# Startup of the decoder-layer kernel: state-space input loads split over separate semaphores and two DMA queues, and the first tensor-engine work reordered

A Trainium2 kernel in raw Bass, reviewed for correctness before it was run.

## The reference

~~~python
import numpy as np
import jax
import jax.numpy as jnp
def _softmax(x, axis=-1):
    return jax.nn.softmax(x, axis=axis)
def _gelu(x):
    return jax.nn.gelu(x, approximate=True)
def _silu(x):
    return jax.nn.silu(x)
def _sigmoid(x):
    return jax.nn.sigmoid(x)
def _layernorm(x, axis=-1, eps=1e-05):
    m = jnp.mean(x, axis=axis, keepdims=True)
    v = jnp.var(x, axis=axis, keepdims=True)
    return (x - m) / jnp.sqrt(v + eps)
def _scatter_add(tgt, idx, src, axis=0):
    return tgt.at[idx].add(src)
def _segment_sum(src, seg, n):
    return jax.ops.segment_sum(src, seg, n)
kernel_name = 'mk_decoder_preln_d1_seqx_r8_4970b2'
def setup_inputs(seed: int=0):
    np.random.seed(seed)
    _w = jnp.asarray
    def _rec_inputs():
        import jax
        import jax.numpy as jnp
        _rk = jax.random.key(seed)
        x = 4.136e-05 + 0.9999 * jax.random.normal(jax.random.fold_in(_rk, 1), (4, 256, 256), jnp.float32)
        _lenS = 256 - jax.random.randint(jax.random.fold_in(_rk, 7), (4,), 0, max(1, 256 // 4) + 1, jnp.int32)
        _lenS2 = 256 - jax.random.randint(jax.random.fold_in(_rk, 8), (4,), 0, max(1, 256 // 4) + 1, jnp.int32)
        _ctx_1024P = jax.random.normal(jax.random.fold_in(_rk, 11), (4, 16, 128), jnp.float32)
        _ctx_1024c = jax.random.dirichlet(jax.random.fold_in(_rk, 511), 0.3 * jnp.ones((16,), jnp.float32), (4, 256))
        _ctx_1024t = jnp.einsum('bsk,bkd->bsd', _ctx_1024c, _ctx_1024P)
        _ctx_1024t = _ctx_1024t * jax.lax.rsqrt(jnp.mean(jnp.square(_ctx_1024t)) + 1e-12) * 0.953939
        ctx_1024 = -0.000292821 + 1.00034 * (_ctx_1024t + 0.3 * jax.random.normal(jax.random.fold_in(_rk, 611), (4, 256, 128), jnp.float32))
        return (x, ctx_1024)
    x, ctx_1024 = _rec_inputs()
    def _L0_attn_setup():
        import jax, jax.numpy as jnp
        import numpy as np
        B, S, HID = (1, 256, 256)
        H, KVH, HD = (32, 8, 64)
        THETA = 10000.0
        def _rotate_half(x):
            x1, x2 = jnp.split(x, 2, axis=-1)
            return jnp.concatenate([-x2, x1], axis=-1)
        def _rope_cos_sin(seq_len, head_dim, theta, dtype):
            inv_freq = 1.0 / theta ** (jnp.arange(0, head_dim, 2, dtype=jnp.float32) / head_dim)
            pos = jnp.arange(seq_len, dtype=jnp.float32)
            freqs = pos[:, None] * inv_freq[None, :]
            emb = jnp.concatenate([freqs, freqs], axis=-1)
            return (jnp.cos(emb).astype(dtype), jnp.sin(emb).astype(dtype))
        key = jax.random.key(seed)
        k0, k1, k2, k3, k4 = jax.random.split(key, 5)
        w = lambda k, shape: jax.random.normal(k, shape, dtype=jnp.float32) * 0.02
        return {'hidden_states': jax.random.normal(k0, (B, S, HID), dtype=jnp.float32), 'Wq': w(k1, (H * HD, HID)), 'Wk': w(k2, (KVH * HD, HID)), 'Wv': w(k3, (KVH * HD, HID)), 'Wo': w(k4, (HID, H * HD))}
    _L0_attn_all = _L0_attn_setup()
    _L0_attn_in = {k: v for k, v in _L0_attn_all.items() if k in ('Wq', 'Wk', 'Wv', 'Wo')}
    del _L0_attn_all
    def _L0_xattn_setup():
        import jax, jax.numpy as jnp
        import numpy as np
        import math
        B, L, DM = (2, 256, 128)
        DS, DC, EXP = (16, 4, 2)
        DI = EXP * DM
        DR = math.ceil(DM / 16)
        DT_MIN, DT_MAX, DT_FLOOR = (0.001, 0.1, 0.0001)
        def _ssm_forward(hidden_states, z, in_proj_w, conv_w, conv_b, x_proj_w, dt_proj_w, dt_proj_b, A_log, D):
            b = hidden_states.shape[0]
            x = jnp.einsum('ed,bld->bel', in_proj_w, hidden_states)
            xp = jnp.pad(x, ((0, 0), (0, 0), (DC - 1, 0)))
            xc = jax.lax.conv_general_dilated(xp, conv_w[:, None, :], window_strides=(1,), padding='VALID', dimension_numbers=('NCH', 'OIH', 'NCH'), feature_group_count=DI)
            u = jax.nn.silu(xc + conv_b[None, :, None])
            x_dbl = jnp.einsum('ke,bel->bkl', x_proj_w, u)
            dt_lo = x_dbl[:, :DR]
            Bm = x_dbl[:, DR:DR + DS]
            Cm = x_dbl[:, DR + DS:]
            delta = jax.nn.softplus(jnp.einsum('er,brl->bel', dt_proj_w, dt_lo) + dt_proj_b[None, :, None])
            A = -jnp.exp(A_log)
            def step(state, xs):
                d_t, B_t, C_t, u_t = xs
                dA = jnp.exp(d_t[..., None] * A)
                state = state * dA + (d_t * u_t)[..., None] * B_t[:, None, :]
                y_t = jnp.einsum('ben,bn->be', state, C_t)
                return (state, y_t)
            xs = (jnp.moveaxis(delta, -1, 0), jnp.moveaxis(Bm, -1, 0), jnp.moveaxis(Cm, -1, 0), jnp.moveaxis(u, -1, 0))
            state0 = jnp.zeros((b, DI, DS), delta.dtype)
            _, ys = jax.lax.scan(step, state0, xs)
            y = jnp.moveaxis(ys, 0, -1)
            y = y + D[None, :, None] * u
            y = y * jax.nn.silu(z)
            return jnp.swapaxes(y, 1, 2)
        key = jax.random.key(seed)
        ks = jax.random.split(key, 8)
        hidden_states = jax.random.normal(ks[0], (B, L, DM), jnp.float32)
        z = jax.random.normal(ks[1], (B, DI, L), jnp.float32)
        in_proj_w = jax.random.normal(ks[2], (DI, DM), jnp.float32) * DM ** (-0.5)
        conv_w = jax.random.normal(ks[3], (DI, DC), jnp.float32) * DC ** (-0.5)
        conv_b = jnp.zeros((DI,), jnp.float32)
        x_proj_w = jax.random.normal(ks[4], (DR + 2 * DS, DI), jnp.float32) * DI ** (-0.5)
        dt_std = DR ** (-0.5)
        dt_proj_w = jax.random.uniform(ks[5], (DI, DR), jnp.float32, -dt_std, dt_std)
        dt = jnp.exp(jax.random.uniform(ks[6], (DI,), jnp.float32) * (math.log(DT_MAX) - math.log(DT_MIN)) + math.log(DT_MIN))
        dt = jnp.clip(dt, DT_FLOOR)
        dt_proj_b = dt + jnp.log(-jnp.expm1(-dt))
        A_log = jnp.log(jnp.broadcast_to(jnp.arange(1, DS + 1, dtype=jnp.float32), (DI, DS)))
        D = jnp.ones((DI,), jnp.float32)
        return dict(hidden_states=hidden_states, z=z, in_proj_w=in_proj_w, conv_w=conv_w, conv_b=conv_b, x_proj_w=x_proj_w, dt_proj_w=dt_proj_w, dt_proj_b=dt_proj_b, A_log=A_log, D=D)
    _L0_xattn_all = _L0_xattn_setup()
    _L0_xattn_in = {k: v for k, v in _L0_xattn_all.items() if k in ('in_proj_w', 'conv_w', 'conv_b', 'x_proj_w', 'dt_proj_w', 'dt_proj_b', 'A_log', 'D')}
    del _L0_xattn_all
    def _L0_ffn_setup():
        import jax, jax.numpy as jnp
        import numpy as np
        DIM = 256
        HID = 704
        ZERO_POINT = 128.0
        def _qlinear(x, wq, scale):
            W = (wq.astype(jnp.float32) - ZERO_POINT) * scale[:, None]
            return jnp.einsum('bsd,hd->bsh', x, W)
        key = jax.random.key(seed)
        ks = jax.random.split(key, 7)
        B, S = (4, 256)
        sg = jax.random.uniform(ks[1], (HID,)) * (0.02 / np.sqrt(DIM)) + 0.0001
        su = jax.random.uniform(ks[3], (HID,)) * (0.02 / np.sqrt(DIM)) + 0.0001
        sd = jax.random.uniform(ks[5], (DIM,)) * (0.02 / np.sqrt(HID)) + 0.0001
        return {'x': jax.random.normal(ks[0], (B, S, DIM), dtype=jnp.float32), 'wq_gate': jax.random.randint(ks[2], (HID, DIM), 0, 32, dtype=jnp.int32), 's_gate': sg, 'wq_up': jax.random.randint(ks[4], (HID, DIM), 0, 32, dtype=jnp.int32), 's_up': su, 'wq_down': jax.random.randint(ks[6], (DIM, HID), 0, 32, dtype=jnp.int32), 's_down': sd}
    _L0_ffn_all = _L0_ffn_setup()
    _L0_ffn_in = {k: v for k, v in _L0_ffn_all.items() if k in ('wq_gate', 's_gate', 'wq_up', 's_up', 'wq_down', 's_down')}
    del _L0_ffn_all
    return {'x': x, 'ctx_1024': ctx_1024, 'L0_attn_Wq': _L0_attn_in['Wq'], 'L0_attn_Wk': _L0_attn_in['Wk'], 'L0_attn_Wv': _L0_attn_in['Wv'], 'L0_attn_Wo': _L0_attn_in['Wo'], 'L0_xattn_in_proj_w': _L0_xattn_in['in_proj_w'], 'L0_xattn_conv_w': _L0_xattn_in['conv_w'], 'L0_xattn_conv_b': _L0_xattn_in['conv_b'], 'L0_xattn_x_proj_w': _L0_xattn_in['x_proj_w'], 'L0_xattn_dt_proj_w': _L0_xattn_in['dt_proj_w'], 'L0_xattn_dt_proj_b': _L0_xattn_in['dt_proj_b'], 'L0_xattn_A_log': _L0_xattn_in['A_log'], 'L0_xattn_D': _L0_xattn_in['D'], 'L0_ffn_wq_gate': _L0_ffn_in['wq_gate'], 'L0_ffn_s_gate': _L0_ffn_in['s_gate'], 'L0_ffn_wq_up': _L0_ffn_in['wq_up'], 'L0_ffn_s_up': _L0_ffn_in['s_up'], 'L0_ffn_wq_down': _L0_ffn_in['wq_down'], 'L0_ffn_s_down': _L0_ffn_in['s_down']}
def reference(x, ctx_1024, L0_attn_Wq, L0_attn_Wk, L0_attn_Wv, L0_attn_Wo, L0_xattn_in_proj_w, L0_xattn_conv_w, L0_xattn_conv_b, L0_xattn_x_proj_w, L0_xattn_dt_proj_w, L0_xattn_dt_proj_b, L0_xattn_A_log, L0_xattn_D, L0_ffn_wq_gate, L0_ffn_s_gate, L0_ffn_wq_up, L0_ffn_s_up, L0_ffn_wq_down, L0_ffn_s_down):
    import jax
    import jax.numpy as jnp
    def _L0_attn_ref(hidden_states, Wq, Wk, Wv, Wo):
        import jax, jax.numpy as jnp
        import numpy as np
        B, S, HID = (1, 256, 256)
        H, KVH, HD = (32, 8, 64)
        THETA = 10000.0
        def _rotate_half(x):
            x1, x2 = jnp.split(x, 2, axis=-1)
            return jnp.concatenate([-x2, x1], axis=-1)
        def _rope_cos_sin(seq_len, head_dim, theta, dtype):
            inv_freq = 1.0 / theta ** (jnp.arange(0, head_dim, 2, dtype=jnp.float32) / head_dim)
            pos = jnp.arange(seq_len, dtype=jnp.float32)
            freqs = pos[:, None] * inv_freq[None, :]
            emb = jnp.concatenate([freqs, freqs], axis=-1)
            return (jnp.cos(emb).astype(dtype), jnp.sin(emb).astype(dtype))
        b, s, _ = hidden_states.shape
        dtype = hidden_states.dtype
        q = (hidden_states @ Wq.T).reshape(b, s, H, HD).transpose(0, 2, 1, 3)
        k = (hidden_states @ Wk.T).reshape(b, s, KVH, HD).transpose(0, 2, 1, 3)
        v = (hidden_states @ Wv.T).reshape(b, s, KVH, HD).transpose(0, 2, 1, 3)
        cos, sin = _rope_cos_sin(s, HD, THETA, dtype)
        apply_rope = lambda x: x * cos + _rotate_half(x) * sin
        q = apply_rope(q)
        k = apply_rope(k)
        groups = H // KVH
        k = jnp.repeat(k, groups, axis=1)
        v = jnp.repeat(v, groups, axis=1)
        scale = 1.0 / jnp.sqrt(jnp.asarray(HD, dtype=dtype))
        logits = jnp.einsum('bhqd,bhkd->bhqk', q, k) * scale
        causal = jnp.tril(jnp.ones((s, s), dtype=bool))
        logits = jnp.where(causal, logits, jnp.finfo(dtype).min)
        attn = jax.nn.softmax(logits, axis=-1)
        out = jnp.einsum('bhqk,bhkd->bhqd', attn, v)
        out = out.transpose(0, 2, 1, 3).reshape(b, s, H * HD)
        return out @ Wo.T
    def _L0_xattn_ref(hidden_states, z, in_proj_w, conv_w, conv_b, x_proj_w, dt_proj_w, dt_proj_b, A_log, D):
        import jax, jax.numpy as jnp
        import numpy as np
        import math
        B, L, DM = (2, 256, 128)
        DS, DC, EXP = (16, 4, 2)
        DI = EXP * DM
        DR = math.ceil(DM / 16)
        DT_MIN, DT_MAX, DT_FLOOR = (0.001, 0.1, 0.0001)
        def _ssm_forward(hidden_states, z, in_proj_w, conv_w, conv_b, x_proj_w, dt_proj_w, dt_proj_b, A_log, D):
            b = hidden_states.shape[0]
            x = jnp.einsum('ed,bld->bel', in_proj_w, hidden_states)
            xp = jnp.pad(x, ((0, 0), (0, 0), (DC - 1, 0)))
            xc = jax.lax.conv_general_dilated(xp, conv_w[:, None, :], window_strides=(1,), padding='VALID', dimension_numbers=('NCH', 'OIH', 'NCH'), feature_group_count=DI)
            u = jax.nn.silu(xc + conv_b[None, :, None])
            x_dbl = jnp.einsum('ke,bel->bkl', x_proj_w, u)
            dt_lo = x_dbl[:, :DR]
            Bm = x_dbl[:, DR:DR + DS]
            Cm = x_dbl[:, DR + DS:]
            delta = jax.nn.softplus(jnp.einsum('er,brl->bel', dt_proj_w, dt_lo) + dt_proj_b[None, :, None])
            A = -jnp.exp(A_log)
            def step(state, xs):
                d_t, B_t, C_t, u_t = xs
                dA = jnp.exp(d_t[..., None] * A)
                state = state * dA + (d_t * u_t)[..., None] * B_t[:, None, :]
                y_t = jnp.einsum('ben,bn->be', state, C_t)
                return (state, y_t)
            xs = (jnp.moveaxis(delta, -1, 0), jnp.moveaxis(Bm, -1, 0), jnp.moveaxis(Cm, -1, 0), jnp.moveaxis(u, -1, 0))
            state0 = jnp.zeros((b, DI, DS), delta.dtype)
            _, ys = jax.lax.scan(step, state0, xs)
            y = jnp.moveaxis(ys, 0, -1)
            y = y + D[None, :, None] * u
            y = y * jax.nn.silu(z)
            return jnp.swapaxes(y, 1, 2)
        return _ssm_forward(hidden_states, z, in_proj_w, conv_w, conv_b, x_proj_w, dt_proj_w, dt_proj_b, A_log, D)
    def _L0_ffn_ref(x, wq_gate, s_gate, wq_up, s_up, wq_down, s_down):
        import jax, jax.numpy as jnp
        import numpy as np
        DIM = 256
        HID = 704
        ZERO_POINT = 128.0
        def _qlinear(x, wq, scale):
            W = (wq.astype(jnp.float32) - ZERO_POINT) * scale[:, None]
            return jnp.einsum('bsd,hd->bsh', x, W)
        gate = _qlinear(x, wq_gate, s_gate)
        gate = jax.nn.silu(gate)
        up = _qlinear(x, wq_up, s_up)
        return _qlinear(gate * up, wq_down, s_down)
    x = x + _L0_attn_ref(_layernorm(x, axis=-1), L0_attn_Wq, L0_attn_Wk, L0_attn_Wv, L0_attn_Wo)
    x = x + _L0_xattn_ref(ctx_1024, _layernorm(x, axis=-1), L0_xattn_in_proj_w, L0_xattn_conv_w, L0_xattn_conv_b, L0_xattn_x_proj_w, L0_xattn_dt_proj_w, L0_xattn_dt_proj_b, L0_xattn_A_log, L0_xattn_D)
    x = x + _L0_ffn_ref(_layernorm(x, axis=-1), L0_ffn_wq_gate, L0_ffn_s_gate, L0_ffn_wq_up, L0_ffn_s_up, L0_ffn_wq_down, L0_ffn_s_down)
    return x
_drawn_inputs = setup_inputs
def setup_inputs(seed=0):
    import zlib
    import numpy as np
    out = dict(_drawn_inputs(seed))
    spreads = {'L0_xattn_conv_b': (0.0, 0.1), 'L0_xattn_D': (1.0, 0.2)}
    factors = {'L0_attn_Wq': 8.0,
     'L0_attn_Wk': 8.0,
     'L0_xattn_dt_proj_w': 6.223,
     'L0_ffn_s_gate': 8.0,
     'L0_ffn_s_up': 8.0,
     'L0_ffn_s_down': 8.0}
    for name, (base, spread) in spreads.items():
        noise = np.random.default_rng([zlib.crc32(name.encode()), seed]).standard_normal(out[name].shape)
        drawn = base * np.exp(spread * noise) if base else spread * noise
        out[name] = jnp.asarray(drawn.astype(out[name].dtype))
    for name, factor in factors.items():
        out[name] = (out[name] * factor).astype(out[name].dtype)
    return out
~~~

## The kernel before

This version passed the check below.

Parts that the change does not touch are left out, as marked.

~~~python
from contextlib import ExitStack
import numpy as np
import concourse.bass as bass
from concourse import mybir
F32 = mybir.dt.float32
BF16 = mybir.dt.bfloat16
I32 = mybir.dt.int32
ALU = mybir.AluOpType
ACT = mybir.ActivationFunctionType
AX = mybir.AxisListType
P = 128
B, S, HID = 4, 256, 256
H, KVH, HD = 32, 8, 64
GRP = H // KVH
TB = S // P
KT = HID // P
UNITS = B * KVH
ROT = (GRP + 1) * HD
QKC = ROT + HD
GC = (GRP + 2) * HD
NS = 16
DM = 128
DI = 256
EB = DI // P
DC = 4
DR = 8
XR = DR + 2 * NS
L = B * S
HF = 704
HT = -(-HF // P)
HP = [min(P, HF - P * i) for i in range(HT)]
EPS = 1e-5
ZERO_POINT = 128.0
MASKED = -3.0e38
LAG = 4
LAST_SCANS = [1, 2, 2, 2, 2, 2, 1, 0]
NPAR = DC + 3 + NS
def decoder_layer(nc, x, ctx_t, wqkv_t, wo_t, cos_t, sin_t, inproj_t, ssm_par, xproj_t, dtproj_t,
                  wgate_t, wup_t, wdown_t, s_gate, s_up, s_down, bc_scratch, out):
    ctx = ExitStack()
    with ctx:
        def sb(name, shape, dt=F32):
            return ctx.enter_context(nc.sbuf_tensor(name, shape, dt))
        def sem(name):
            return ctx.enter_context(nc.semaphore(name))
# ... lines 46 to 84 left out
        attn_t = sb("attn_t", [P, H // 2, S])
        par = sb("par", [P, EB, NPAR])
        a_neg = sb("a_neg", [P, EB, NS])
        a_exp = sb("a_exp", [P, EB, NS])
        inproj = sb("inproj", [P, DI])
        xproj = sb("xproj", [P, EB, XR])
        dtproj = sb("dtproj", [DR, DI])
        delta = sb("delta", [P, EB, L])
        du = sb("du", [P, EB, L])
        y = sb("y", [P, EB, L])
        decay = sb("decay", [P, 2, L])
        state = sb("state", [P, 2, L])
        bc = sb("bc", [P, 2, 2, L])
        ctxs = bc[:, 0, 0, :]
        u_s = bc[:, 1, :, :]
        conv_in = attn_t[:].rearrange("p a s -> p (a s)")[:, 0:EB * B * (S + DC - 1)].rearrange(
            "p (e b s) -> p e b s", e=EB, b=B)
        xdbl = attn_t[:].rearrange("p a s -> p (a s)")[0:XR, 3 * L:4 * L]
        flat_n = qkn[:].rearrange("p r t n -> p (r t n)")
        flat_t = qkt[:].rearrange("p r k s -> p (r k s)")
        sz = flat_n[:, 0:TB * HID].rearrange("p (t n) -> p t n", t=TB)
        gz = flat_n[:, TB * HID:2 * TB * HID].rearrange("p (t n) -> p t n", t=TB)
        xh2 = flat_t[:, 0:TB * HID].rearrange("p (t n) -> p t n", t=TB)
        xh2_t = flat_t[:, TB * HID:2 * TB * HID].rearrange("p (k n) -> p k n", k=KT)
        gate = ropec[:].rearrange("p t n -> p (t n)")[:, 0:2 * S].rearrange("p (r s) -> p r s", r=2)
        hid_t = prob1[:].rearrange("p a b s -> p (a b s)")[:, 0:HT * S].rearrange(
            "p (h s) -> p h s", h=HT)
        ps_s = ctx.enter_context(nc.psum_tensor("ps_s", [P, 3, 512], F32))
        ps_r = ctx.enter_context(nc.psum_tensor("ps_r", [P, 2, 512], F32))
        ps_p = ctx.enter_context(nc.psum_tensor("ps_p", [P, 2, 512], F32))
        ps_o = ctx.enter_context(nc.psum_tensor("ps_o", [P, 512], F32))
        x_in, ssm_in, wqkv_in, tab_in, wo_in, ffn_in = (
            sem(n) for n in ("x_in", "ssm_in", "wqkv_in", "tab_in", "wo_in", "ffn_in"))
        wqkv_in2 = sem("wqkv_in2")
        bc_out, bc_in0, bc_in1, out_done = (sem(n) for n in ("bc_out", "bc_in0", "bc_in1", "out_done"))
        bc_in = [bc_in0, bc_in1]
        consts = sem("consts")
        ln_stat, ln_rstd, ln_x = sem("ln_stat"), sem("ln_rstd"), sem("ln_x")
        xt_ps, xt_sb, xt_ready = sem("xt_ps"), sem("xt_sb"), sem("xt_ready")
        v_chain, p_chain = sem("v_chain"), sem("p_chain")
        inp_ps, inp_sb, u_done = sem("inp_ps"), sem("inp_sb"), sem("u_done")
        conv_done0, conv_done1 = sem("conv_done0"), sem("conv_done1")
        xdbl_ps, xdbl_sb, dt_ps, dt_v = sem("xdbl_ps"), sem("xdbl_sb"), sem("dt_ps"), sem("dt_v")
        sp_e, sp_w, sp_l, a_done = sem("sp_e"), sem("sp_w"), sem("sp_l"), sem("a_done")
        sp_c = sem("sp_c")
        ssm_ready = sem("ssm_ready")
        proj_done = sem("proj_done")
        qkt_done = sem("qkt_done")
        score_done = sem("score_done")
        even_done = sem("even_done")
        pt_done = sem("pt_done")
        pv_done = sem("pv_done")
        wo_done = sem("wo_done")
        rope_mul = sem("rope_mul")
        v_copied = sem("v_copied")
        nmax_done = sem("nmax_done")
        rinv_done = sem("rinv_done")
        pt_dve = sem("pt_dve")
        pt_act = sem("pt_act")
        qkt_copied = sem("qkt_copied")
        exp_done = sem("exp_done")
        attn_copied = sem("attn_copied")
        rope_add = sem("rope_add")
        norm_done = sem("norm_done")
        decay_done = sem("decay_done")
        decay_free = sem("decay_free")
        drive_done = sem("drive_done")
        hc_done = sem("hc_done")
        state_free = sem("state_free")
        x1_done = sem("x1_done")
        st1_done = sem("st1_done")
        r1_done = sem("r1_done")
        sz_done, gz_done = sem("sz_done"), sem("gz_done")
        gt_ps, x2_done, st2_done, r2_done = sem("gt_ps"), sem("x2_done"), sem("st2_done"), sem("r2_done")
        xh2_done, x2t_ps, x2t_sb = sem("xh2_done"), sem("x2t_ps"), sem("x2t_sb")
        bn2_done = sem("bn2_done")
        gu_ps, gate_done, hid_done = sem("gu_ps"), sem("gate_done"), sem("hid_done")
        dn_ps, res_done = sem("dn_ps"), sem("res_done")
        wq_done = sem("wq_done")
        LAST = B - 1
        def scans(b, g):
            if g < 0:
                return [(b, g - LAG)]
            if isinstance(b, int) and b == LAST:
                at = sum(LAST_SCANS[:g]) - LAG
                return [(b, at + i) for i in range(LAST_SCANS[g])]
            return [(b, g - LAG)] if not isinstance(b, int) or b * KVH + g >= LAG else []
        mulof = lambda v, k: k * v
        block = ctx.enter_context(nc.Block())
        @block.sync
        def _(sp):
            sp.dma_start(xs[:], x.rearrange("(t p) n -> p t n", p=P)).then_inc(x_in, 16)
            w = wqkv_t.rearrange("(k p) g n -> p k g n", p=P)
            sp.dma_start(wqkv[:, :, 0:2, :], w[:, :, 0:2, :]).then_inc(wqkv_in, 16)
            sp.dma_start(cos_s[:], cos_t.rearrange("(t p) n -> p t n", p=P)).then_inc(tab_in, 16)
            sp.dma_start(sin_s[:], sin_t.rearrange("(t p) n -> p t n", p=P)).then_inc(tab_in, 16)
            sp.dma_start(wqkv[:, :, 2:KVH, :], w[:, :, 2:KVH, :]).then_inc(wqkv_in2, 16)
            sp.wait_ge(xdbl_sb, 2)
            sp.dma_start(bc_scratch, xdbl[DR:XR, :]).then_inc(bc_out, 16)
            sp.wait_ge(bc_out, 16)
            def load_bc(n):
                for c in range(2):
                    sp.dma_start(bc[:, n, c, :], bc_scratch[c * NS + n:c * NS + n + 1, :].to_broadcast([P, L])
                                 ).then_inc(bc_in[n], 16)
            load_bc(0)
            sp.dma_start(wo[:], wo_t.rearrange("(k p) n -> p k n", p=P)).then_inc(wo_in, 16)
            for i, w in enumerate((wgate_t, wup_t)):
                sp.dma_start(wgu_i[:, i, :, :], w.rearrange("(k p) n -> p k n", p=P)).then_inc(ffn_in, 16)
            full = P * (HT - 1)
            sp.dma_start(wdn_i[:, 0:HT - 1, :], wdown_t[0:full, :].rearrange("(k p) n -> p k n", p=P)
                         ).then_inc(ffn_in, 16)
            sp.dma_start(wdn_i[0:HP[-1], HT - 1, :], wdown_t[full:HF, :]).then_inc(ffn_in, 16)
            for i, s in enumerate((s_gate, s_up)):
                with nc.allow_non_contiguous_dma(reason="704 scales, once"):
                    sp.dma_start(sgu[:, i, 0:HT - 1], s[0:full].rearrange("(k p) -> p k", p=P)
                                 ).then_inc(ffn_in, 16)
                    sp.dma_start(sgu[0:HP[-1], i, HT - 1:HT], s[full:HF].rearrange("(p k) -> p k", k=1)
                                 ).then_inc(ffn_in, 16)
            sp.dma_start(sdn[:], s_down.rearrange("(a n) -> a n", a=1).to_broadcast([P, HID])
                         ).then_inc(ffn_in, 16)
            sp.wait_ge(ssm_ready, 5)
            load_bc(1)
            with sp.Fori(0, NS // 2 - 1) as j:
                for k in range(2):
                    sp.wait_ge(hc_done, j * 4 + 2 * k + 2)
                    for c in range(2):
                        sp.dma_start(bc[:, k, c, :],
                                     bc_scratch[bass.ds(j * 2 + (c * NS + k + 2), 1), :].to_broadcast([P, L])
                                     ).then_inc(bc_in[k], 16)
            with sp.Fori(0, B) as b:
                sp.wait_ge(res_done, b + 1)
                sp.dma_start(out[bass.ds(b, 1), :, :].rearrange("b (t p) n -> p (b t) n", p=P),
                             x1[:, bass.ds(b * TB, TB), :]).then_inc(out_done, 16)
            sp.wait_ge(out_done, 16 * B)
        @block.gpsimd
        def _(pool):
            pool.sem_inc(norm_done, 1)
            nc.gpsimd.memset(half[:], -0.5).then_inc(consts, 1)
            nc.gpsimd.memset(eps[:], EPS).then_inc(consts, 1)
            nc.gpsimd.memset(ident[:], 0.0).then_inc(consts, 1)
            nc.gpsimd.memset(ident_b[:], 0.0).then_inc(consts, 1)
            nc.gpsimd.memset(mask0[:], 0.0).then_inc(consts, 1)
            nc.gpsimd.memset(mask1[:], 0.0).then_inc(consts, 1)
            nc.gpsimd.memset(conv_in[:, :, :, 0:DC - 1], 0.0).then_inc(consts, 1)
            pool.wait_ge(consts, 7)
            for m in (ident, ident_b):
                nc.gpsimd.affine_select(out=m[:], in_=m[:], compare_op=ALU.not_equal, fill=1.0, base=0,
                                        pattern=[[-1, P]], channel_multiplier=1).then_inc(consts, 1)
            m0 = mask0[:].rearrange("p (h k) -> p h k", h=GRP)
            m1 = mask1[:].rearrange("p (h t k) -> p h t k", h=2, t=TB)[:, :, 1, :]
            nc.gpsimd.affine_select(out=m0, in_=m0, compare_op=ALU.is_ge, fill=MASKED, base=0,
                                    pattern=[[0, GRP], [-1, P]], channel_multiplier=1).then_inc(consts, 1)
            nc.gpsimd.affine_select(out=m1, in_=m1, compare_op=ALU.is_ge,
                                    fill=MASKED, base=0, pattern=[[0, 2], [-1, P]],
                                    channel_multiplier=1).then_inc(consts, 1)
            pool.wait_ge(ln_stat, B * TB)
            nc.gpsimd.tensor_scalar(rstd[:], mv[:, :, 1], EPS, 1.0, ALU.add, ALU.mult).then_inc(p_chain, 1)
            pool.wait_ge(p_chain, 1)
            nc.gpsimd.tensor_tensor(rstd[:], rstd[:], half[:], ALU.pow).then_inc(ln_rstd, 1)
            by_batch = lambda v: v.rearrange("p (b s) -> p b s", b=B)
            acc, tap = by_batch(du[:, 1, :]), by_batch(y[:, 1, :])
            pool.wait_ge(ssm_in, 16 * 5)
            pool.wait_ge(inp_sb, 2 * EB)
            nc.gpsimd.tensor_scalar(acc, conv_in[:, 1, :, 0:S], par[:, 1, 0:1], par[:, 1, DC:DC + 1],
                                    ALU.mult, ALU.add).then_inc(conv_done1, 1)
            for j in range(1, DC):
                if j > 1:
                    pool.wait_ge(conv_done1, 2 * j - 1)
                nc.gpsimd.tensor_scalar(tap, conv_in[:, 1, :, j:j + S], par[:, 1, j:j + 1], 1.0,
                                        ALU.mult, ALU.mult).then_inc(conv_done1, 1)
                pool.wait_ge(conv_done1, 2 * j)
                nc.gpsimd.tensor_tensor(acc, acc, tap, ALU.add).then_inc(conv_done1, 1)
            nc.gpsimd.memset(rsum[:], 0.0).then_inc(state_free, 1)
            nc.gpsimd.memset(rinv[:], 0.0).then_inc(state_free, 1)
            def add_rope(b, g):
                u = mulof(b, KVH) + g
                for t in range(TB):
                    pool.wait_ge(rope_mul, u * 4 + 2 * (t + 1))
                    if t == 0 and not (isinstance(b, int) and 8 * b + g < 2):
                        pool.wait_ge(qkt_done, u * 2 - 2)
                    o = qkn[:, g % 2, t, :]
                    nc.gpsimd.tensor_tensor(o[:, 0:ROT], ropec[:, t, :], ropes[:, t, :], ALU.add
                                            ).then_inc(rope_add, 1)
                    nc.gpsimd.tensor_tensor(o[:, ROT:QKC], ropec[:, t, ROT - HD:], ropes[:, t, ROT - HD:],
                                            ALU.add).then_inc(rope_add, 1)
            def normalise(b, g):
                u = mulof(b, KVH) + g
                pool.wait_ge(consts, 11)
                pool.wait_ge(rinv_done, u + 1)
                for h in range(GRP):
                    nc.gpsimd.tensor_scalar(prob0[:, g % 2, h, :], prob0[:, g % 2, h, :],
                                            rinv[:, g % 2, h:h + 1], 1.0, ALU.mult, ALU.mult
                                            ).then_inc(norm_done, 1)
                for h in range(GRP):
                    nc.gpsimd.tensor_scalar(prob1[:, g % 2, h, :], prob1[:, g % 2, h, :],
                                            rinv[:, g % 2, GRP + h:GRP + h + 1], 1.0, ALU.mult, ALU.mult
                                            ).then_inc(norm_done, 1)
            def add_y(b, g):
                u = mulof(b, KVH) + g
                pool.wait_ge(hc_done, u + 1)
                pool.wait_ge(state_free, u + 1)
                nc.gpsimd.tensor_tensor(y[:, g % 2, :], y[:, g % 2, :], state[:, g % 2, :], ALU.add
                                        ).then_inc(state_free, 1)
# ... lines 288 to 290 left out
            def x1_rstd(lo, hi, step):
                r = rstd1[:, lo * TB:hi * TB]
                pool.wait_ge(st1_done, hi * TB)
                nc.gpsimd.tensor_scalar(r, mv1[:, lo * TB:hi * TB, 1], EPS, 1.0, ALU.add, ALU.mult
                                        ).then_inc(p_chain, 1)
                pool.wait_ge(p_chain, step)
                nc.gpsimd.tensor_tensor(r, r, half[:, lo * TB:hi * TB], ALU.pow).then_inc(r1_done, 1)
            def batch(b, first, last):
# ... lines 299 to 308 left out
            batch(0, True, False)
            with pool.Fori(1, LAST) as b:
                batch(b, False, False)
            batch(LAST, False, True)
            def ffn_rstd(b):
                pool.wait_ge(st2_done, mulof(b, TB) + TB)
                nc.gpsimd.tensor_tensor(rstd2[:], mv2[:, :, 1], eps[:], ALU.add).then_inc(p_chain, 1)
                pool.wait_ge(p_chain, b + (4 if not isinstance(b, int) else 3))
                nc.gpsimd.tensor_tensor(rstd2[:], rstd2[:], half[:, 0:TB], ALU.pow).then_inc(r2_done, 1)
            ffn_rstd(0)
            x1_rstd(LAST, B, 4)
            with pool.Fori(1, B) as b:
                ffn_rstd(b)
        @block.scalar
        def _(act):
# ... lines 324 to 332 left out
            def exps(b, g, part):
                u = mulof(b, KVH) + g
                act.wait_ge(nmax_done, u * 3 + 3 - part)
                r = g % 2
                for k in range(GRP if part == 0 else 2):
                    if part == 0:
                        o, i, c = prob0[:, r, k, :], ps_s[:, 0, k * P:(k + 1) * P], k
                    else:
                        c = GRP + 2 * (part - 1) + k
                        o, i = prob1[:, r, c - GRP, :], ps_s[:, part, k * S:(k + 1) * S]
                    nc.scalar.activation(o, i, ACT.Exp, bias=nmax[:, r, c:c + 1],
                                         accum_out=rsum[:, r, c:c + 1]).then_inc(exp_done, 1)
            def copy_pt(b, g, fill):
                u = mulof(b, KVH) + g
                act.wait_ge(pt_done, u * 3 + fill + 1)
                nc.scalar.activation(pt[:, fill, :], ps_r[:, (5 * g + fill) % 2, :], ACT.Copy
                                     ).then_inc(pt_act, 1)
            def copy_attn(b, g):
                u = mulof(b, KVH) + g
                act.wait_ge(pv_done, u + 1)
                if g == 0 and not (isinstance(b, int) and b == 0):
                    act.wait_ge(wo_done, b + 1)
                nc.scalar.activation(attn_t[:, 2 * g:2 * g + 2, :],
                                     ps_o[:].rearrange("p (k s) -> p k s", k=2), ACT.Copy
                                     ).then_inc(attn_copied, 1)
            def decays(b, g):
                u = mulof(b, KVH) + g
                n = b * (KVH // 2) + g // 2
                act.wait_ge(decay_free, u + 1)
                nc.scalar.activation(
                    decay[:, g % 2, :].rearrange("p (b s) -> p b s", b=B)[:, :, 1:],
                    delta[:, g % 2, :].rearrange("p (b s) -> p b s", b=B)[:, :, 1:],
                    ACT.Exp, scale=a_neg[:, g % 2, bass.ds(n, 1)]).then_inc(decay_done, 1)
            nc.scalar.dma_start(ctxs, ctx_t).then_inc(ssm_in, 16)
            nc.scalar.dma_start(inproj[:], inproj_t).then_inc(ssm_in, 16)
            nc.scalar.dma_start(par[:], ssm_par.rearrange("(e p) n -> p e n", p=P)).then_inc(ssm_in, 16)
            nc.scalar.dma_start(xproj[:], xproj_t.rearrange("(e p) n -> p e n", p=P)).then_inc(ssm_in, 16)
            nc.scalar.dma_start(dtproj[:], dtproj_t).then_inc(ssm_in, 16)
            act.sem_inc(pt_act, 1)
            act.sem_inc(attn_copied, 1)
            act.wait_ge(consts, 7)
            for i in range(2 * EB):
                e, h = divmod(i, 2)
                act.wait_ge(inp_ps, i + 1)
                src = ps_s[:, i, :] if i < 3 else ps_o[:]
                nc.scalar.activation(conv_in[:, e, 2 * h:2 * h + 2, DC - 1:],
                                     src.rearrange("p (b s) -> p b s", b=2), ACT.Copy).then_inc(inp_sb, 1)
            for i in range(B):
                act.wait_ge(xt_ps, i + 1)
                nc.scalar.activation(xt_all[:, :, i * S:(i + 1) * S],
                                     (ps_r[:, i % 2, :]).rearrange("p (k s) -> p k s", k=KT), ACT.Copy
                                     ).then_inc(xt_sb, 1)
            for e, (done, n) in enumerate(((conv_done0, DC), (conv_done1, 2 * DC - 1))):
                act.wait_ge(done, n)
                nc.scalar.activation(u_s[:, e, :], du[:, e, :], ACT.Silu).then_inc(u_done, 1)
            copy_qkt(0, 0)
            copy_qkt(0, 1)
            for i in range(2):
                act.wait_ge(xdbl_ps, i + 1)
                nc.scalar.activation(xdbl[:, i * 512:(i + 1) * 512], ps_p[0:XR, i, :], ACT.Copy
                                     ).then_inc(xdbl_sb, 1)
            for part in (2, 1, 0):
                exps(0, 0, part)
            nc.scalar.activation(a_exp[:], par[:, :, DC + 3:], ACT.Exp).then_inc(a_done, 1)
            def prepare_scan(g):
                for e in range(EB):
                    if g == 0:
                        act.wait_ge(dt_v, 2 * (e + 1))
                        nc.scalar.activation(decay[:, e, :], delta[:, e, :], ACT.Abs).then_inc(sp_e, 1)
                        act.wait_ge(sp_e, 2 * e + 1)
                        nc.scalar.activation(decay[:, e, :], decay[:, e, :], ACT.Exp, scale=-1.0
# ... lines 404 to 470 left out
        def _(dve):
# ... lines 472 to 487 left out
            for i in range(B * TB):
                nc.vector.tensor_scalar(x1[:, i, :], xs[:, i, :], mv[:, i, 0:1], rstd[:, i:i + 1],
                                        ALU.subtract, ALU.mult).then_inc(ln_x, 1)
            dve.wait_ge(xt_sb, 1)
            nc.vector.tensor_copy(xt[:], xt_all[:, :, 0:S]).then_inc(xt_ready, 1)
            def rope(b, g):
                u = mulof(b, KVH) + g
                for t in range(TB):
                    dve.wait_ge(proj_done, u * 2 + t + 1)
                    if not (isinstance(b, int) and 8 * b + g < 1):
                        dve.wait_ge(rope_add, u * 4 - 2 * (TB - 1 - t))
                    q = ps_p[:, t, 0:ROT]
                    nc.vector.tensor_tensor(ropec[:, t, :], q, cos_s[:, t, :], ALU.mult).then_inc(rope_mul, 1)
                    swapped = q.rearrange("p (h two d) -> p h two d", two=2, d=HD // 2)[:, :, ::-1, :]
                    nc.vector.tensor_tensor(
                        ropes[:, t, :].rearrange("p (h two d) -> p h two d", two=2, d=HD // 2), swapped,
                        sin_s[:, t, :].rearrange("p (h two d) -> p h two d", two=2, d=HD // 2),
                        ALU.mult).then_inc(rope_mul, 1)
                    nc.vector.tensor_copy(vv[:, g % 4, t, :], ps_p[:, t, ROT:GC]).then_inc(v_copied, 1)
            def negmax(b, g):
                u = mulof(b, KVH) + g
                for part in (2, 1, 0):
                    dve.wait_ge(score_done, u * 3 + 3 - part)
                    k, c = (GRP, 0) if part == 0 else (2, GRP + 2 * (part - 1))
                    nc.vector.tensor_reduce(nmax[:, g % 2, c:c + k],
                                            ps_s[:, part, :].rearrange("p (k s) -> p k s", k=k),
                                            AX.X, ALU.max, negate=True).then_inc(nmax_done, 1)
            def reciprocals(b, g):
                u = mulof(b, KVH) + g
                dve.wait_ge(exp_done, u * 8 + 8)
                if not (isinstance(b, int) and 8 * b + g < 2):
                    dve.wait_ge(norm_done, u * 8 - 7)
                nc.vector.reciprocal(rinv[:, g % 2, :], rsum[:, g % 2, :]).then_inc(rinv_done, 1)
            dve.wait_ge(ssm_in, 16 * 5)
            dve.wait_ge(inp_sb, 2)
            acc = du[:, 0, :].rearrange("p (b s) -> p b s", b=B)
            nc.vector.tensor_scalar(acc, conv_in[:, 0, :, 0:S], par[:, 0, 0:1], par[:, 0, DC:DC + 1],
                                    ALU.mult, ALU.add).then_inc(conv_done0, 1)
            for j in range(1, DC):
                dve.wait_ge(conv_done0, j)
                nc.vector.scalar_tensor_tensor(acc, conv_in[:, 0, :, j:j + S], par[:, 0, j:j + 1], acc,
                                               ALU.mult, ALU.add).then_inc(conv_done0, 1)
            dve.wait_ge(tab_in, 32)
            rope(0, 0)
            rope(0, 1)
            negmax(0, 0)
            for e in range(EB):
                for h in range(2):
                    dve.wait_ge(dt_ps, 2 * e + h + 1)
                    nc.vector.tensor_scalar(delta[:, e, h * 512:(h + 1) * 512], ps_r[:, h, :],
                                            par[:, e, DC + 1:DC + 2], None, ALU.add).then_inc(dt_v, 1)
            reciprocals(0, 0)
            def prepare_scan(g):
                if g == 1:
                    dve.wait_ge(a_done, 1)
                    nc.vector.tensor_scalar(a_neg[:], a_exp[:], -1.0, None, ALU.mult).then_inc(ssm_ready, 1)
                    for e in range(EB):
                        dve.wait_ge(sp_e, 2 * (e + 1))
                        nc.vector.tensor_scalar(state[:, e, :], decay[:, e, :], 1.0, None, ALU.add
                                                ).then_inc(sp_w, 1)
                    for e in range(EB):
                        dve.wait_ge(sp_w, e + 1)
                        nc.vector.scalar_tensor_tensor(decay[:, e, :], state[:, e, :], 1.0, decay[:, e, :],
                                                       ALU.subtract, ALU.subtract).then_inc(sp_c, 1)
                if g >= 2:
                    e = g - 2
                    dve.wait_ge(sp_c, e + 1)
# ... lines 555 to 559 left out
                    nc.vector.tensor_tensor(du[:, e, :], delta[:, e, :], u_s[:, e, :], ALU.mult
                                            ).then_inc(ssm_ready, 1)
                    nc.vector.tensor_scalar(y[:, e, :], u_s[:, e, :], par[:, e, DC + 2:DC + 3], None, ALU.mult
                                            ).then_inc(ssm_ready, 1)
                    nc.vector.memset(decay[:, e, :].rearrange("p (b s) -> p b s", b=B)[:, :, 0:1], 0.0
# ... lines 565 to 686 left out
            def result(b):
                dve.wait_ge(dn_ps, b * TB + TB)
                nc.vector.tensor_tensor(x1[:, bass.ds(b * TB, TB), :], ps_p[:, :, 0:HID],
                                        xs[:, bass.ds(b * TB, TB), :], ALU.add).then_inc(res_done, 1)
            def ffn(b, last):
                if not last:
                    gate_z(b + 1)
                hidden(b)
                if not last:
                    norm_x2(b + 1)
                result(b)
            gate_z(0)
            norm_x2(0)
            add_attention(LAST)
            x1_stats(LAST, B)
            x1_nmr(LAST, B, 3)
            ffn(0, False)
            with dve.Fori(1, LAST) as b:
                ffn(b, False)
            ffn(LAST, True)
        @block.tensor
        def _(pe):
            pe.sem_inc(wo_done, 1)
            pe.wait_ge(consts, 11)
            def transpose_x(i):
                pe.wait_ge(ln_x, TB * (i + 1))
                if i >= 2:
                    pe.wait_ge(xt_sb, i - 1)
                for k in range(KT):
                    for t in range(TB):
                        last = nc.tensor.transpose(ps_r[:, i % 2, k * S + t * P:k * S + (t + 1) * P],
                                                   x1[:, i * TB + t, k * P:(k + 1) * P], ident[:])
                last.then_inc(xt_ps, 1)
            pe.wait_ge(ssm_in, 16 * 5)
            for i in range(2 * EB):
                e, h = divmod(i, 2)
                dst = ps_s[:, i, :] if i < 3 else ps_o[:]
                nc.tensor.matmul(dst, inproj[:, e * P:(e + 1) * P], ctxs[:, h * 512:(h + 1) * 512],
                                 start=True, stop=True).then_inc(inp_ps, 1)
            for i in range(B):
                transpose_x(i)
            def project(b, g):
                u = mulof(b, KVH) + g
                gg = g % KVH
                if gg == 0:
                    pe.wait_ge(xt_ready, b + 1 + g // KVH)
                for t in range(TB):
                    if not (isinstance(b, int) and 8 * b + g < 1):
                        pe.wait_ge(rope_mul, u * 4 - 2 * (TB - 1 - t))
                        pe.wait_ge(v_copied, u * 2 - (TB - 1 - t))
                    for k in range(KT):
                        last = nc.tensor.matmul(ps_p[:, t, 0:GC], xt[:, k, t * P:(t + 1) * P],
                                                wqkv[:, k, gg, :], start=(k == 0), stop=(k == KT - 1))
                    last.then_inc(proj_done, 1)
            def transpose_qk(b, g):
                u = mulof(b, KVH) + g
                slot = g - 2
                for t in range(TB):
                    pe.wait_ge(rope_add, u * 4 + 2 * (t + 1))
                    bank = (5 * slot + 3 + t) % 2
                    if t == 0:
                        if isinstance(b, int) and b == 0 and g == 0:
                            pe.wait_ge(xt_sb, B)
                        else:
                            pe.wait_ge(qkt_copied, u * 2)
                        if slot >= 0:
                            pe.wait_ge(pt_dve, u)
# ... lines 754 to 758 left out
                    last.then_inc(qkt_done, 1)
            def scores(b, g):
                u = mulof(b, KVH) + g
                r = g % 2
# ... lines 763 to 808 left out
                u = mulof(b, KVH) + g
                if not (isinstance(b, int) and 8 * b + g < 1):
                    pe.wait_ge(attn_copied, u + 1)
                    if g == 0:
                        pe.wait_ge(x1_done, b + 1)
                pe.wait_ge(v_copied, u * 2 + 2)
                pe.wait_ge(pt_act, u * 2 + 3)
                pe.wait_ge(pt_dve, u + 2)
                for pair in range(GRP // 2):
                    for part in range(2):
                        for odd in range(2):
                            o = ps_o[odd * HD:(odd + 1) * HD, :]
                            if part == 0:
                                last = nc.tensor.matmul(o[:, pair * S:(pair + 1) * S], vv[:, g % 4, 0, :],
                                                        pt[:, pair, odd * S:(odd + 1) * S], start=True, stop=False)
                            else:
                                h = 2 * pair + odd
                                last = nc.tensor.matmul(o[:, pair * S + P:(pair + 1) * S], vv[:, g % 4, 1, :],
                                                        pt[:, 2, h * P:(h + 1) * P], start=False, stop=True)
                last.then_inc(pv_done, 1)
            def out_project(b):
                pe.wait_ge(wo_in, 16)
                pe.wait_ge(attn_copied, b * 8 + 9)
                for t in range(TB):
                    for k in range(H // 2):
                        last = nc.tensor.matmul(ps_o[:, t * HID:(t + 1) * HID], attn_t[:, k, t * P:(t + 1) * P],
                                                wo[:, k, :], start=(k == 0), stop=(k == H // 2 - 1))
                last.then_inc(wo_done, 1)
            pe.wait_ge(wqkv_in, 16)
            project(0, 0)
            project(0, 1)
            transpose_qk(0, 0)
            transpose_qk(0, 1)
            scores(0, 0)
            pe.wait_ge(u_done, EB)
            pe.wait_ge(rope_mul, 8)
            pe.wait_ge(v_copied, 4)
            for h in range(2):
                for e in range(EB):
                    last = nc.tensor.matmul(ps_p[0:XR, h, :], xproj[:, e, :], u_s[:, e, h * 512:(h + 1) * 512],
                                            start=(e == 0), stop=(e == EB - 1))
                last.then_inc(xdbl_ps, 1)
            pe.wait_ge(xdbl_sb, 2)
            pe.wait_ge(qkt_copied, 4)
            for e in range(EB):
                for h in range(2):
                    if e == 1:
                        pe.wait_ge(dt_v, h + 1)
                    nc.tensor.matmul(ps_r[:, h, :], dtproj[:, e * P:(e + 1) * P], xdbl[0:DR, h * 512:(h + 1) * 512],
                                     start=True, stop=True).then_inc(dt_ps, 1)
            pe.wait_ge(wqkv_in2, 16)
            pe.wait_ge(dt_v, 2 * EB)
            project(0, 2)
            def batch(b, last):
                for g in range(KVH):
                    if not (last and g + 1 >= KVH):
                        scores(b, g + 1)
                    transpose_p(b, g, not (last and g + 1 >= KVH))
                    values(b, g)
                    if not (last and g + 2 >= KVH):
                        transpose_qk(b, g + 2)
                    if not (last and g + 3 >= KVH):
                        project(b, g + 3)
                if last:
                    transpose_gz(0)
                out_project(b)
            def transpose_gz(b):
                pe.wait_ge(gz_done, b + 1)
                if isinstance(b, int) and b == 0:
                    pe.wait_ge(pt_dve, 1 + UNITS)
                    pe.wait_ge(pt_act, 1 + 2 * UNITS)
                else:
                    pe.wait_ge(x2_done, b)
                for lt in range(TB):
                    for et in range(EB):
                        last = nc.tensor.transpose(ps_r[:, 0, lt * HID + et * P:lt * HID + (et + 1) * P],
# ... lines 885 to 933 left out
def kernel(x, ctx_1024, L0_attn_Wq, L0_attn_Wk, L0_attn_Wv, L0_attn_Wo, L0_xattn_in_proj_w, L0_xattn_conv_w,
# ... lines 935 to 943 left out
    cos_t = (np.tile(cos, (1, 2 * (GRP + 1))) * scale).astype(np.float32)
    sin_t = (np.tile(np.concatenate([-sin, sin], 1), (1, GRP + 1)) * scale).astype(np.float32)
    rows = [np.asarray(w).reshape(KVH, -1, HID) for w in (L0_attn_Wq, L0_attn_Wk, L0_attn_Wv)]
    column = lambda v: np.asarray(v).reshape(DI, -1)
    arrays = {
        "x": np.asarray(x).reshape(L, HID),
        "ctx_t": np.asarray(ctx_1024).reshape(L, DM).T,
        "wqkv_t": np.concatenate(rows, 1).transpose(2, 0, 1),
        "wo_t": np.asarray(L0_attn_Wo).T,
        "cos_t": cos_t,
        "sin_t": sin_t,
        "inproj_t": np.asarray(L0_xattn_in_proj_w).T,
        "ssm_par": np.concatenate([column(v) for v in (L0_xattn_conv_w, L0_xattn_conv_b, L0_xattn_dt_proj_b,
                                                       L0_xattn_D, L0_xattn_A_log)], 1),
        "xproj_t": np.asarray(L0_xattn_x_proj_w).T,
        "dtproj_t": np.asarray(L0_xattn_dt_proj_w).T,
        "wgate_t": np.asarray(L0_ffn_wq_gate).T,
        "wup_t": np.asarray(L0_ffn_wq_up).T,
# ... lines 962 to 968 left out
    args = [nc.dram_tensor(k, v.shape, mybir.dt.from_np(v.dtype), kind="ExternalInput").ap()
            for k, v in arrays.items()]
    bc_scratch = nc.dram_tensor("bc_scratch", (2 * NS, L), F32, kind="Internal").ap()
    out = nc.dram_tensor("out", (B, S, HID), F32, kind="ExternalOutput").ap()
# ... lines 973 to 976 left out
~~~

## The change

The change shortens the path to the state-space scan at kernel start. The five small state-space loads no longer share one semaphore: the input projection and context get `ctx_in`, the parameters get `par_in`, and `xproj`/`dtproj` move to the sync queue and keep `ssm_in`, so each consumer waits only for the data it reads. On the tensor engine the `xproj` product is issued before the first attention scores. That lets `xdbl`, its trip through `bc_scratch` and the loads of `bc` begin earlier, while the scores follow without touching the same PSUM banks.

~~~diff
--- before.py
+++ after.py
@@ -114,9 +114,9 @@
         ps_p = ctx.enter_context(nc.psum_tensor("ps_p", [P, 2, 512], F32))
         ps_o = ctx.enter_context(nc.psum_tensor("ps_o", [P, 512], F32))
         x_in, ssm_in, wqkv_in, tab_in, wo_in, ffn_in = (
             sem(n) for n in ("x_in", "ssm_in", "wqkv_in", "tab_in", "wo_in", "ffn_in"))
-        wqkv_in2 = sem("wqkv_in2")
+        wqkv_in2, ctx_in, par_in = sem("wqkv_in2"), sem("ctx_in"), sem("par_in")
         bc_out, bc_in0, bc_in1, out_done = (sem(n) for n in ("bc_out", "bc_in0", "bc_in1", "out_done"))
         bc_in = [bc_in0, bc_in1]
         consts = sem("consts")
         ln_stat, ln_rstd, ln_x = sem("ln_stat"), sem("ln_rstd"), sem("ln_x")
@@ -173,8 +173,10 @@
         block = ctx.enter_context(nc.Block())
         @block.sync
         def _(sp):
             sp.dma_start(xs[:], x.rearrange("(t p) n -> p t n", p=P)).then_inc(x_in, 16)
+            sp.dma_start(xproj[:], xproj_t.rearrange("(e p) n -> p e n", p=P)).then_inc(ssm_in, 16)
+            sp.dma_start(dtproj[:], dtproj_t).then_inc(ssm_in, 16)
             w = wqkv_t.rearrange("(k p) g n -> p k g n", p=P)
             sp.dma_start(wqkv[:, :, 0:2, :], w[:, :, 0:2, :]).then_inc(wqkv_in, 16)
             sp.dma_start(cos_s[:], cos_t.rearrange("(t p) n -> p t n", p=P)).then_inc(tab_in, 16)
             sp.dma_start(sin_s[:], sin_t.rearrange("(t p) n -> p t n", p=P)).then_inc(tab_in, 16)
@@ -242,9 +244,9 @@
             pool.wait_ge(p_chain, 1)
             nc.gpsimd.tensor_tensor(rstd[:], rstd[:], half[:], ALU.pow).then_inc(ln_rstd, 1)
             by_batch = lambda v: v.rearrange("p (b s) -> p b s", b=B)
             acc, tap = by_batch(du[:, 1, :]), by_batch(y[:, 1, :])
-            pool.wait_ge(ssm_in, 16 * 5)
+            pool.wait_ge(par_in, 16)
             pool.wait_ge(inp_sb, 2 * EB)
             nc.gpsimd.tensor_scalar(acc, conv_in[:, 1, :, 0:S], par[:, 1, 0:1], par[:, 1, DC:DC + 1],
                                     ALU.mult, ALU.add).then_inc(conv_done1, 1)
             for j in range(1, DC):
@@ -362,13 +364,11 @@
                 nc.scalar.activation(
                     decay[:, g % 2, :].rearrange("p (b s) -> p b s", b=B)[:, :, 1:],
                     delta[:, g % 2, :].rearrange("p (b s) -> p b s", b=B)[:, :, 1:],
                     ACT.Exp, scale=a_neg[:, g % 2, bass.ds(n, 1)]).then_inc(decay_done, 1)
-            nc.scalar.dma_start(ctxs, ctx_t).then_inc(ssm_in, 16)
-            nc.scalar.dma_start(inproj[:], inproj_t).then_inc(ssm_in, 16)
-            nc.scalar.dma_start(par[:], ssm_par.rearrange("(e p) n -> p e n", p=P)).then_inc(ssm_in, 16)
-            nc.scalar.dma_start(xproj[:], xproj_t.rearrange("(e p) n -> p e n", p=P)).then_inc(ssm_in, 16)
-            nc.scalar.dma_start(dtproj[:], dtproj_t).then_inc(ssm_in, 16)
+            nc.scalar.dma_start(inproj[:], inproj_t).then_inc(ctx_in, 16)
+            nc.scalar.dma_start(ctxs, ctx_t).then_inc(ctx_in, 16)
+            nc.scalar.dma_start(par[:], ssm_par.rearrange("(e p) n -> p e n", p=P)).then_inc(par_in, 16)
             act.sem_inc(pt_act, 1)
             act.sem_inc(attn_copied, 1)
             act.wait_ge(consts, 7)
             for i in range(2 * EB):
@@ -517,9 +517,9 @@
                 dve.wait_ge(exp_done, u * 8 + 8)
                 if not (isinstance(b, int) and 8 * b + g < 2):
                     dve.wait_ge(norm_done, u * 8 - 7)
                 nc.vector.reciprocal(rinv[:, g % 2, :], rsum[:, g % 2, :]).then_inc(rinv_done, 1)
-            dve.wait_ge(ssm_in, 16 * 5)
+            dve.wait_ge(par_in, 16)
             dve.wait_ge(inp_sb, 2)
             acc = du[:, 0, :].rearrange("p (b s) -> p b s", b=B)
             nc.vector.tensor_scalar(acc, conv_in[:, 0, :, 0:S], par[:, 0, 0:1], par[:, 0, DC:DC + 1],
                                     ALU.mult, ALU.add).then_inc(conv_done0, 1)
@@ -716,9 +716,9 @@
                     for t in range(TB):
                         last = nc.tensor.transpose(ps_r[:, i % 2, k * S + t * P:k * S + (t + 1) * P],
                                                    x1[:, i * TB + t, k * P:(k + 1) * P], ident[:])
                 last.then_inc(xt_ps, 1)
-            pe.wait_ge(ssm_in, 16 * 5)
+            pe.wait_ge(ctx_in, 32)
             for i in range(2 * EB):
                 e, h = divmod(i, 2)
                 dst = ps_s[:, i, :] if i < 3 else ps_o[:]
                 nc.tensor.matmul(dst, inproj[:, e * P:(e + 1) * P], ctxs[:, h * 512:(h + 1) * 512],
@@ -838,17 +838,18 @@
             project(0, 0)
             project(0, 1)
             transpose_qk(0, 0)
             transpose_qk(0, 1)
-            scores(0, 0)
+            pe.wait_ge(ssm_in, 32)
             pe.wait_ge(u_done, EB)
             pe.wait_ge(rope_mul, 8)
             pe.wait_ge(v_copied, 4)
             for h in range(2):
                 for e in range(EB):
                     last = nc.tensor.matmul(ps_p[0:XR, h, :], xproj[:, e, :], u_s[:, e, h * 512:(h + 1) * 512],
                                             start=(e == 0), stop=(e == EB - 1))
                 last.then_inc(xdbl_ps, 1)
+            scores(0, 0)
             pe.wait_ge(xdbl_sb, 2)
             pe.wait_ge(qkt_copied, 4)
             for e in range(EB):
                 for h in range(2):
~~~

## The check

The check is the build for the chip, then a run in the instruction-level simulator with its race detector on. The run must end, and the outputs must be finite and agree with the reference within bounds. The ways it can end:

A. it passes
B. a data race: two accesses to the same memory (SBUF, PSUM or DRAM) that nothing orders, a PSUM bank conflict among them
C. a semaphore race: a wait that different increments can meet, or an increment or clear that is not ordered with a wait and can change what the wait sees
D. deadlock or hang: instructions wait on each other for ever, whether the build finds the cycle, the simulator stops, or the run times out
E. NaN or inf turns up in an output or on the way
F. wrong values: finite, but they differ from the reference by more than the check allows
G. a read of memory that was never written or still holds another tile's data, or an access out of bounds
H. the build refuses the kernel: no space, an operand or instruction that the hardware rules do not allow, or a check of the builder such as low-precision accumulation
I. the chip stops the program with an error

## The review, before the run

**Semaphore counts.** `ctx_in` receives two DMA increments of 16 and its one visible wait is `pe.wait_ge(ctx_in, 32)`. `par_in` receives one and is waited at 16 on Pool and DVE. `ssm_in` now receives two, `xproj` and `dtproj` from SP, and PE waits for 32. Every wait asks for the full total, so no partial mix of two DMAs can satisfy it. A leftover `ssm_in, 16 * 5` would hang, since only 32 ever arrives. All three visible old waits were rewritten. What remains is the chance of one in an omitted region.

**Who reads what.**
- `inproj` and `ctxs` are read only by the PE input matmuls, directly after `ctx_in` reaches 32.
- `xproj` and `dtproj` are read by PE after `pe.wait_ge(ssm_in, 32)`, which precedes both products in program order.
- `par` is read on DVE and Pool after their own `par_in` wait. ACT reads `par[:, :, DC + 3:]` for `a_exp` with no direct wait. It has already waited for `conv_done0` at 4 and `conv_done1` at 7, and their producers ran behind `par_in`, so the order is transitive as before.

**Reuse of `bc`.** `ctxs` is `bc[:, 0, 0, :]` and `load_bc(0)` overwrites it. SP first waits for `xdbl_sb` at 2. That follows the ACT copies, then `xdbl_ps`, then PE past its input matmuls and past `ctx_in`. Both the DMA write and the PE reads of `ctxs` are therefore ordered first. `u_s` is `bc[:, 1]`. PE's `xproj` reads of it finish before the same SP wait, and `load_bc(1)` also waits for `ssm_ready` at 5, after the DVE reads (1 + 2·2).

**Moved `scores(0, 0)`: deadlock.**
- The `xproj` product needs `u_done`, `rope_mul` 8 and `v_copied` 4.
- ACT issues both Silus before `copy_qkt`; they depend only on the convolutions.
- DVE finishes `rope(0, 0)` and `rope(0, 1)` before `negmax(0, 0)`, the first DVE instruction that needs the scores.
- ACT copies `xdbl` before `exps(0, 0)`, which now matches PE order.
- PE's later `dt_v` wait for e = 1 needs DVE past `negmax`; the scores are issued before the dt matmuls, so that is met.

No cycle appears.

**PSUM banks.** ps_s, ps_r, ps_p and ps_o take 3 + 2 + 2 + 1 = 8 banks. The `xproj` product writes `ps_p` after all DVE reads of units 0 and 1. While ACT drains `ps_p`, PE writes scores into `ps_s`, which are different banks. The ACT reads of `ps_s` for `conv_in` precede the scores: `transpose_qk(0, 0)` waits for `xt_sb` at B, and those copies follow the `inp_sb` copies on ACT. `ps_r` is reused by the dt matmuls only after `qkt_copied` 4. `project(0, 2)` still waits for `dt_v`, and PE has waited for `xdbl_sb` 2 before it overwrites `ps_p`.

**Orders that the old position supplied.** `xdbl_sb` no longer implies that the first scores are complete. The visible SP work behind it touches `xdbl`, `bc_scratch`, `bc`, later weight buffers and at the end `x1` and `out`, none of them a visible operand of the scores. DVE and ACT learn of the scores through `score_done` and `nmax_done`, unchanged.

**SBUF aliases.** `conv_in` uses 2·4·259 = 2072 columns of `attn_t` and `xdbl` starts at column 3072. They do not overlap.

**Build and numerics.** Two more semaphores make roughly 79, below the 256 on the core, of which some are reserved. Both DMA issuers, SP and ACT, are hardware-descriptor queues, and shapes and dtypes are the same. No arithmetic or accumulation flag changes, and the moved scores and the product accumulate in different banks.

**Least trusted place.** The moved `scores(0, 0)`, because its body and the buffer declarations are not shown and a weight buffer loaded behind `xdbl_sb` could share memory with one of its operands. Those operands stay in use in later units, so such sharing would already have failed.

Chances: A 93%, B 2.5%, C 0.5%, D 2.5%, E 0.2%, F 0.5%, G 0.4%, H 0.3%, I 0.1%.

Forecast: A.

## The result

The version passed the check.

## Which parts matter

Each of these was run through the same check:

- the change without its part at lines 177 to 177 (from `w = wqkv_t.rearrange("(k p) g n -> p k g n", p=P)`) of the kernel before: deadlocked ("DeadlockException: Deadlock detected! / simulate(): machine quiescent with 33 timeline(s) still parked — deadlock: /   core 0 I-1796: parked on SemWait { wait: SyncWait { sync_type: semaphore, id: 139, ant_name: Some("score_done"), wait_mode: sem_ge_imm, wait_value: Some(1), wait_reg: None }, receive_overhead_ns: 7 }")
- the change without its part at lines 246 to 370 (from `pool.wait_ge(ssm_in, 16 * 5)`) of the kernel before: failed with a data race ("RaceCondition: Single-core race (core 0) / WRITE(xproj) without proper synchronization with prior op WRITE(xproj) that updates ssm_in to 32, but this WRITE only waited on ssm_in >= 0. Both are SDMA packets (numbered per (queue, engine) ring, over the whole run, in the order their producers registered them): prior is packets on HWDGE queue of SP (qSPDynamicHW) engines 0,1,2,3,4,5,6,7,8,9,10,11,12,13,14,15 (#1 on engine 0); current is packets on HWDGE queue of Activation (qActDynamicHW) engines 0,1,2,3,4,5,6,7,8,9,10,11,12,13,14,15 (#3 on engine 0): differ")

## Why

**Each group of loads is signalled on its own semaphore, and every visible wait asks for the full total.** `ctx_in` gets two increments of 16, from `inproj` and `ctxs`, and PE waits for 32. `par_in` gets one, and Pool and DVE wait for 16. `ssm_in` gets two from SP, and PE waits for 32 ahead of both `xproj` and `dtproj` products. No wait can be met by part of one load and part of another. A surviving `ssm_in, 16 * 5` would never have been met, since only 32 now arrives. The clean finish rules that out for the left-out regions too.

**The move between the two issuing engines has to be done on both sides.** Two runs with a part left out show this.

- Without the two SP loads, nothing increments `ssm_in`. In code order, PE meets `pe.wait_ge(ssm_in, 32)` before `scores(0, 0)`. DVE meets `negmax(0, 0)`, whose first wait is `score_done` at 0·3 + 3 − 2 = 1. PE waits for loads that no engine issues, and DVE waits for PE. The tool prints a waiter on `score_done` with value 1, which fits DVE. The root is a missing producer, not a cycle between engines.
- Without the Pool and ACT part, ACT still issues all five old loads and SP issues its two as well. `xproj` then has two unordered writers, and the tool reports a race between writes of `xproj` on the SP and Activation queues. In that version `ctx_in` and `par_in` would also never rise, but the race was reported first.

**The `xproj` product placed ahead of the first scores needs almost nothing new.** `transpose_qk(0, 1)` stands before it on PE and, for its second half, waits for `rope_add` at 1·4 + 2·2 = 8. Pool adds that half only after `rope_mul` reaches 8, so PE's `rope_mul` wait is already met. The same transpose waits for `qkt_copied` at 2, and on ACT `copy_qkt(0, 0)` follows both Silus, so `u_done` is met or close to it. The waits that can really delay PE there are `v_copied` at 4 and `ssm_in` at 32. Neither depends on the scores: DVE finishes both `rope` calls before `negmax(0, 0)`, and SP issues the two loads without a wait in front of them.

**The scores still come early enough.** On DVE, `negmax(0, 0)` precedes the loop that produces `dt_v`. On PE, the dt matmuls with e = 1 wait for `dt_v`. Had `scores(0, 0)` moved below the dt matmuls, PE would wait for `dt_v` before issuing the scores, while DVE waited for `score_done` before producing `dt_v`: a real cycle (not run).

**Memory reuse keeps its order.** `load_bc(0)` overwrites `ctxs`. SP first waits for `xdbl_sb` at 2, which follows ACT's copies, the `xproj` product and, earlier on PE, the matmuls that read `ctxs`. The product writes `ps_p` after DVE has read units 0 and 1 out of it. `project(0, 2)` writes `ps_p` again only after `xdbl_sb` at 2.

**What is not settled.** No run isolates the reorder of the scores, the DVE wait or the `ctx_in` wait. The body of `scores` and some buffer declarations are left out. That nothing loaded behind `xdbl_sb` shares memory with the scores rests on the passing run with the race detector, not on visible lines.

## On a chip

The pass does not show that start-up becomes faster: the Trainium skill's page "DMA: Bandwidth & Descriptors" says that DMAs issued from SP and ACT run on the same 16 DMA engines and interleave, so splitting the loads over two issuers saves only issue time. No timing from the simulator or a chip is shown.

## The review in hindsight

The forecast was right. Two steps decided it: the count of 32, 16 and 32 against the waits, and the trace of DVE order, "PE's later `dt_v` wait for e = 1 needs DVE past `negmax`; the scores are issued before the dt matmuls, so that is met." That sentence names the limit on how far the scores could sink. The remark that a leftover wait for 80 "would hang, since only 32 ever arrives" rests on the same kind of count that the run without the SP loads bears out: a total that never arrives stops PE, and DVE behind it.

One link could have been tighter. The review lists `u_done`, `rope_mul` 8 and `v_copied` 4 as needs of the moved product and clears each from engine order. It does not note that `transpose_qk(0, 1)`, just before the product on PE, already waits for `rope_add` at 8, which implies `rope_mul` 8. That shows in two lines how little the reorder adds.

## What to carry to other kernels

When a load moves from one issuing engine to another, check that the old issue is gone and the new one present: with both, the buffer had two unordered writers; with neither, the consumer's wait was never met. When one semaphore is split, recount the increments for each new one and look for every wait on the old total. A hang report may print only a downstream waiter, so follow the code back to the first wait without a producer.
